# A change to a kernel

A Trainium2 kernel in Tile for eight cores. Each change is traced through the code before it is run; then its result is given, and at the end why.

## The inputs

From the reference program:

~~~python
kernel_name = 'mk_seq_postln_d1_jaxref_r8_1b7d3c'
_drawn_inputs = setup_float32
def setup_float32(seed: int=0):
    np.random.seed(seed)
    _w = jnp.asarray
    def _L0_attn_setup():
        import jax, jax.numpy as jnp
        import numpy as np
        H, P, N, DM = (32, 64, 64, 128)
        DI = H * P
        TH = H * (N // 2)
        DPROJ = 2 * DI + 2 * N + H + TH + H
        def _rms(x, w, eps=1e-05):
            return x * jax.lax.rsqrt(jnp.mean(x * x, -1, keepdims=True) + eps) * w
        key = jax.random.key(0)
        ks = jax.random.split(key, 5)
        return {'u': jax.random.normal(ks[0], (2, 256, DM), jnp.float32), 'in_proj_w': jax.random.normal(ks[1], (DPROJ, DM), jnp.float32) * (1.0 / np.sqrt(DM)), 'dt_bias': jax.random.normal(ks[2], (H,), jnp.float32), 'A_log': jnp.log(jax.random.uniform(ks[3], (H,), jnp.float32, 1.0, 16.0)), 'D': jnp.ones((H,), jnp.float32), 'B_norm_w': jnp.ones((N,), jnp.float32), 'C_norm_w': jnp.ones((N,), jnp.float32), 'B_bias': jnp.ones((H, N), jnp.float32), 'C_bias': jnp.ones((H, N), jnp.float32), 'norm_w': jnp.ones((DI,), jnp.float32), 'out_proj_w': jax.random.normal(ks[4], (DM, DI), jnp.float32) * (1.0 / np.sqrt(DI))}
    _L0_attn_in = _L0_attn_setup()
    def _L0_ffn_setup():
        import jax, jax.numpy as jnp
        import numpy as np
        TOP_K = 2
        CAP_FACTOR = 1.25
        MIN_CAPACITY = 4
        key = jax.random.key(0)
        k1, k2, k3, k4 = jax.random.split(key, 4)
        B, T, C, E = (8, 256, 128, 8)
        x = jax.random.normal(k1, (B, T, C), dtype=jnp.float32)
        w_g = jax.random.normal(k2, (E, C), dtype=jnp.float32) * 0.02
        c_fc = jax.random.normal(k3, (E, C, 4 * C), dtype=jnp.float32) * 0.02
        c_proj = jax.random.normal(k4, (E, 4 * C, C), dtype=jnp.float32) * 0.02
        return {'x': x, 'w_g': w_g, 'c_fc': c_fc, 'c_proj': c_proj}
    _L0_ffn_in = _L0_ffn_setup()
    _d = {'L0_attn_u': _L0_attn_in['u'], 'L0_attn_in_proj_w': _L0_attn_in['in_proj_w'], 'L0_attn_dt_bias': _L0_attn_in['dt_bias'], 'L0_attn_A_log': _L0_attn_in['A_log'], 'L0_attn_D': _L0_attn_in['D'], 'L0_attn_B_norm_w': _L0_attn_in['B_norm_w'], 'L0_attn_C_norm_w': _L0_attn_in['C_norm_w'], 'L0_attn_B_bias': _L0_attn_in['B_bias'], 'L0_attn_C_bias': _L0_attn_in['C_bias'], 'L0_attn_norm_w': _L0_attn_in['norm_w'], 'L0_attn_out_proj_w': _L0_attn_in['out_proj_w'], 'L0_ffn_w_g': _L0_ffn_in['w_g'], 'L0_ffn_c_fc': _L0_ffn_in['c_fc'], 'L0_ffn_c_proj': _L0_ffn_in['c_proj']}
    _x0 = _d['L0_attn_u']
    _d['L0_attn_u'] = jax.random.normal(jax.random.fold_in(jax.random.key(0), 1), (8, 256, 128), dtype=_x0.dtype)
    del _x0
    return _d
def setup_float32(seed=0):
    import zlib
    import numpy as np
    out = dict(_drawn_inputs(seed))
    spreads = {'L0_attn_D': (1.0, 0.6),
     'L0_attn_B_norm_w': (1.0, 0.6),
     'L0_attn_C_norm_w': (1.0, 0.6),
     'L0_attn_B_bias': (1.0, 0.6),
     'L0_attn_C_bias': (1.0, 0.6),
     'L0_attn_norm_w': (1.0, 0.2)}
    factors = {'L0_ffn_w_g': 3.229, 'L0_ffn_c_fc': 3.105, 'L0_ffn_c_proj': 2.85}
    for name, (base, spread) in spreads.items():
        noise = np.random.default_rng([zlib.crc32(name.encode()), seed]).standard_normal(out[name].shape)
        drawn = base * np.exp(spread * noise) if base else spread * noise
        out[name] = jnp.asarray(drawn.astype(out[name].dtype))
    for name, factor in factors.items():
        out[name] = (out[name] * factor).astype(out[name].dtype)
    return out
def setup_inputs():
    return {k: jnp.asarray(v).astype(jnp.bfloat16) for k, v in setup_float32(0).items()}
~~~

## The kernel

This version passes the check below.

~~~python
import numpy as np
import ml_dtypes
import concourse.bass as bass
import concourse.tile as tile
from concourse import mybir
BF = mybir.dt.bfloat16
F16 = mybir.dt.float16
F32 = mybir.dt.float32
F32R = mybir.dt.float32r
ACT = mybir.ActivationFunctionType
OP = mybir.AluOpType
AX = mybir.AxisListType
MAGIC = 12582912.0
INV2PI = float(np.float32(1.0 / (2.0 * np.pi)))
TWOPI = 6.2831845
CAP = 640.0
def input_shard_spec():
    return {"L0_attn_u": (("core_a", "core_b", "hbm"), None, None)}
def _constants():
    s = np.arange(128)[:, None]
    t = np.arange(128)[None, :]
    c = np.zeros((128, 6, 128), np.float32)
    c[:, 0] = s == t
    c[:, 1] = -(s == t).astype(np.float32)
    c[:, 2] = s <= t
    c[:, 3] = s < t
    c[:, 4] = np.where(s > t, -1e30, 0.0)
    c[:, 5, 0:32] = (s % 32) == np.arange(32)[None, :]
    h = np.arange(128)
    c[:, 5, 32:40] = (h[:, None] // 4) == np.arange(8)[None, :]
    c[:, 5, 40:44] = (h[:, None] % 4) == np.arange(4)[None, :]
    return c.reshape(128, 768).astype(ml_dtypes.bfloat16)
def kernel(tc, ins, outs):
    nc = tc.nc
    u = ins["L0_attn_u"]
    W = ins["L0_attn_in_proj_w"]
    out = outs[0]
    cst_d = nc.inline_tensor(_constants(), name="kcst")
    ltm = np.zeros((8, 8, 2, 2, 8), np.float32)
    low = (np.arange(8)[None, :] < np.arange(8)[:, None])[:, :, None]
    ltm[:, :, 0, 0] = ltm[:, :, 1, 1] = low
    ltm[:, :, 1, 0] = 1.0
    lt_d = nc.inline_tensor(ltm.reshape(8, 256), name="klt")
    pid = nc.sync.partition_id()
    from contextlib import ExitStack
    es = ExitStack()
    with es:
        es.enter_context(nc.allow_non_contiguous_dma(reason="small parameter layouts"))
        P = es.enter_context(tc.tile_pool(name="const", bufs=1))
        WK = es.enter_context(tc.tile_pool(name="work", bufs=2))
        RO = es.enter_context(tc.tile_pool(name="ropool", bufs=5))
        EP = es.enter_context(tc.tile_pool(name="epool", bufs=4))
        MP = es.enter_context(tc.tile_pool(name="mpool", bufs=3))
        PS = bass.MemoryType.PSUM
        pre = ExitStack()
        psP = pre.enter_context(tc.tile_pool(name="psP", bufs=3, space=PS))
        psQ = pre.enter_context(tc.tile_pool(name="psQ", bufs=1, space=PS))
        psD = pre.enter_context(tc.tile_pool(name="psD", bufs=2, space=PS))
        es.enter_context(tc.manual_schedule())
        def tP(): return psP.tile([128, 512], F32, name="tP", tag="P")
        def tD(): return psD.tile([128, 2, 512], F32, name="tD", tag="D")
        mm = nc.tensor.matmul
        V = nc.vector
        S = nc.scalar
        G = nc.gpsimd
        SY = nc.sync
        EXPSET = "natural_log_exp_and_others"
        SILUSET = "silu_and_others"
        S.preload_act_table_set(EXPSET)
        uT = P.tile([128, 256], BF, name="uT")
        wT = P.tile([128, 1216], BF, name="wT")
        un = P.tile([128, 2, 128], BF, name="un")
        cst = P.tile([128, 6, 128], BF, name="cst")
        SY.dma_start_transpose(out=wT[:], in_=W[4096:5312, :])
        SY.dma_start_transpose(out=uT[:], in_=u[0, :, :])
        SY.dma_start(out=un[:], in_=u[0, :, :].rearrange("(b p) d -> p b d", p=128))
        SY.dma_start(out=cst[:], in_=cst_d[:, :].rearrange("p (c f) -> p c f", c=6))
        dtb = P.tile([1, 32], BF, name="dtb")
        S.dma_start(out=dtb[:], in_=ins["L0_attn_dt_bias"][:].unsqueeze(0))
        prm = P.tile([32, 2], BF, name="prm")
        S.dma_start(out=prm[:, 0:1], in_=ins["L0_attn_A_log"][:].rearrange("(h o) -> h o", o=1))
        prow = P.tile([25, 128], BF, name="prow")
        bc32 = P.tile([32, 4, 32], BF, name="bc32")
        for k, nm in enumerate(("L0_attn_B_norm_w", "L0_attn_C_norm_w")):
            G.dma_start(out=prow[24:25, 64 * k:64 * k + 64], in_=ins[nm][:].unsqueeze(0))
        G.dma_start(out=bc32[:, 0:2, :], in_=ins["L0_attn_B_bias"][:, :].rearrange("h (c j) -> h c j", c=2))
        G.dma_start(out=bc32[:, 2:4, :], in_=ins["L0_attn_C_bias"][:, :].rearrange("h (c j) -> h c j", c=2))
        wxz = P.tile([128, 2, 2048], BF, name="wxz", tag="A8")
        wxT, wzT = wxz[:, 0], wxz[:, 1]
        SY.dma_start_transpose(out=wxT, in_=W[2048:4096, :])
        SY.dma_start_transpose(out=wzT, in_=W[0:2048, :])
        SY.dma_start(out=prow[16:24, :], in_=ins["L0_ffn_w_g"][:, :])
        SY.dma_start(out=prow[0:16, :], in_=ins["L0_attn_norm_w"][:].rearrange("(c p) -> c p", p=128))
        SY.dma_start(out=prm[:, 1:2], in_=ins["L0_attn_D"][:].rearrange("(h o) -> h o", o=1))
        woT = P.tile([128, 16, 128], BF, name="woT", tag="C4")
        SY.dma_start_transpose(out=woT[:], in_=ins["L0_attn_out_proj_w"][:, :])
        u2 = P.tile([128, 2, 128], BF, name="u2")
        lt = P.tile([128, 256], F32, name="lt", tag="av")
        cpj = P.tile([128, 32, 128], BF, name="cpj")
        I = cst[:, 0, :]
        NI = cst[:, 1, :]
        UT = cst[:, 2, :]
        UTS = cst[:, 3, :]
        NEG = cst[:, 4, :]
        onesb = P.tile([128, 256], BF, name="onesb")
        V.memset(onesb[:], 1.0)
        zerob = P.tile([128, 128], BF, name="zerob")
        V.memset(zerob[:], 0.0)
        onesf = P.tile([32, 256], F32, name="onesf")
        V.memset(onesf[:], 1.0)
        hpi = P.tile([128, 1], F32, name="hpi")
        V.memset(hpi[:], 1.5707963)
        cbias = P.tile([128, 1], F32, name="cbias")
        V.memset(cbias[:], 1e-5)
        arl = P.tile([128, 2, 8, 256], BF, name="arl")
        ones2 = float(np.array([0x3F803F80], np.uint32).view(np.float32)[0])
        G.memset(arl[:].rearrange("p k h t -> p (k h t)").bitcast(F32), ones2)
        xpad = P.tile([128, 2, 16, 3, 64], F32R, name="xpad")
        G.memset(xpad[:, :, :, 1, :].bitcast(F32), 0.0)
        om = P.tile([32, 257], F32, name="om")
        V.memset(om[:, 256:257], 0.0)
        irep = P.tile([128, 4, 4, 32], BF, name="irep")
        nih = P.tile([128, 128], F16, name="nih")
        G.tensor_copy(nih[:], NI)
        G.tensor_copy(irep[:], I.rearrange("p (c j) -> p c j", c=4).unsqueeze(2).to_broadcast([128, 4, 4, 32]))
        wBC = P.tile([128, 4, 4, 32], BF, name="wBC")
        V.tensor_copy(wBC[:], wT[:, 0:128].rearrange("p (c j) -> p c j", c=4).unsqueeze(2).to_broadcast([128, 4, 4, 32]))
        def warm(t, n):
            for _ in range(n):
                mm(t, lhsT=zerob[:], rhs=onesb[:].unsqueeze(1).to_broadcast([128, 2, 256]), start=True, stop=True)
        trig = P.tile([128, 8, 2, 256], F16, name="trig")
        xd = P.tile([128, 2, 2048], F16, name="xd")
        sz = P.tile([128, 16, 256], F32, name="sz")
        yw = P.tile([128, 16, 384], F32R, name="yw")
        angt, krt = {}, {}
        def ang(p):
            ps = angt[p] = tP()[:]
            for j in range(2):
                hg = 2 * p + j
                for w in range(2):
                    mm(ps[:, 256 * j:256 * j + 256], lhsT=wT[:, 160 + 128 * hg:288 + 128 * hg], rhs=cuh[:, w], start=(j + w == 0), stop=(w == 1), skip_group_check=True)
        def kround(p):
            kr = krt[p] = WK.tile([128, 512], F16, name="kr", tag="kr")
            V.tensor_scalar(kr[:], angt[p], MAGIC, MAGIC, op0=OP.add, op1=OP.subtract)
        def nk(p):
            for j in range(2):
                mm(angt[p][:, 256 * j:256 * j + 256], lhsT=nih[:], rhs=krt[p][:, 256 * j:256 * j + 256], start=False, stop=True, skip_group_check=True)
        def absf(p):
            V.tensor_scalar(angt[p].bitcast(mybir.dt.int32), angt[p].bitcast(mybir.dt.int32), 0x7FFFFFFF, None, op0=OP.bitwise_and)
        def sin(p):
            S.activation(trig[:, 2 * p:2 * p + 2, 0, :], angt[p].rearrange("p (j f) -> p j f", j=2), ACT.Sin, scale=TWOPI)
        def cos(p):
            S.activation(trig[:, 2 * p:2 * p + 2, 1, :], angt[p].rearrange("p (j f) -> p j f", j=2), ACT.Sin, scale=-TWOPI, bias=hpi[:])
        def xproj(t, b, k):
            mm(t, lhsT=uT[:, 128 * b:128 * b + 128], rhs=wxT[:, 512 * k:512 * k + 512], start=True, stop=True)
            return lambda: S.copy(xpad[:, b, 4 * k:4 * k + 4, 0:3:2, :], t.rearrange("p (a h f) -> p a h f", a=4, h=2))
        def xdmul0(lo, hi):
            G.tensor_tensor(xd[:, :, 128 * lo:128 * hi].rearrange("p b (a h f) -> p (b a) h f", h=2, f=64) if hi - lo == 1 else
                            xd[:, :, 128 * lo:128 * hi].rearrange("p b (a h f) -> p b a h f", h=2, f=64),
                            xpad[:, :, lo, 0:3:2, :].bitcast(F32) if hi - lo == 1 else xpad[:, :, lo:hi, 0:3:2, :].bitcast(F32),
                            dgT[:, :, 2 * lo:2 * hi].unsqueeze(3).to_broadcast([128, 2, 2, 64]) if hi - lo == 1 else
                            dgT[:, :, 2 * lo:2 * hi].rearrange("p b (a h) -> p b a h", h=2).unsqueeze(4).to_broadcast([128, 2, hi - lo, 2, 64]),
                            op=OP.mult)
        def xdmul(b, k):
            a = 4 * k
            G.tensor_tensor(xd[:, b, 128 * a:128 * a + 512].rearrange("p (a h f) -> p a h f", a=4, h=2),
                            xpad[:, b, a:a + 4, 0:3:2, :].bitcast(F32),
                            dgT[:, b, 2 * a:2 * a + 8].rearrange("p (a h) -> p a h", h=2).unsqueeze(3).to_broadcast([128, 4, 2, 64]),
                            op=OP.mult)
        def zproj(q):
            t = tD()
            for j in range(4):
                mm(t[:, j // 2, 256 * (j % 2):256 * (j % 2) + 256], lhsT=wzT[:, 128 * (4 * q + j):128 * (4 * q + j) + 128],
                   rhs=uT[:], start=True, stop=True)
            return lambda: S.activation(sz[:, 4 * q:4 * q + 4].rearrange("p (b a) f -> p b (a f)", b=2), t[:], ACT.Silu)
        def wo(k):
            G.tensor_tensor(yw[:, 4 * k:4 * k + 4, 0:128], woT[:, 4 * k:4 * k + 4, :],
                            nwp[:, 4 * k:4 * k + 4].unsqueeze(2).to_broadcast([128, 4, 128]), op=OP.mult)
        ros, bbs, pcs, qss = {}, {}, {}, {}
        def bias(hg, cs=(0, 1, 2, 3), on_act=False):
            if 0 in cs:
                bbs[hg] = MP.tile([128, 4, 256], F16, name="bb", tag="bb")
            bb = bbs[hg]
            for c in cs:
                if on_act:
                    S.activation(bb[:, c], bn[:, c], ACT.Identity, bias=bia[:, c, hg:hg + 1])
                else:
                    G.tensor_scalar(bb[:, c], bn[:, c], 1.0, bia[:, c, hg:hg + 1], op0=OP.mult, op1=OP.add)
        def rope_a(hg):
            pc = pcs[hg] = WK.tile([128, 4, 256], F16, name="pc", tag="pc")
            V.tensor_tensor(pc[:], bbs[hg][:], trig[:, hg, 1].unsqueeze(1).to_broadcast([128, 4, 256]), op=OP.mult)
        def qs_(hg):
            qs = qss[hg] = WK.tile([128, 4, 256], F16, name="qs", tag="qs")
            V.tensor_tensor(qs[:], bbs[hg][:], trig[:, hg, 0].unsqueeze(1).to_broadcast([128, 4, 256]), op=OP.mult)
        def ro_(hg, eng=G):
            qs = qss[hg]
            ro = ros[hg] = RO.tile([128, 4, 256], F16, name="ro", tag="ro")
            pc = pcs[hg]
            (G if 3 <= hg < 7 else V).tensor_tensor(ro[:, 0:4:2], pc[:, 0:4:2], qs[:, 1:4:2], op=OP.subtract)
            eng.tensor_tensor(ro[:, 1:4:2], qs[:, 0:4:2], pc[:, 1:4:2], op=OP.add)
        def rope_b(hg, eng=G):
            qs_(hg)
            ro_(hg, eng)
        warm(tP()[:], 9)
        psd = tP()
        mm(psd[0:32, 0:256], lhsT=wT[:, 128:160], rhs=uT[:], start=True, stop=False)
        mm(psd[0:32, 0:256], lhsT=dtb[:], rhs=onesb[0:1, :], start=False, stop=True)
        mm(psd[0:32, 256:512], lhsT=wT[:, 1184:1216], rhs=uT[:], start=True, stop=True)
        av = P.tile([32, 512], F32, name="av", tag="avv")
        prawt = tD()
        praw = [prawt[:, 0], prawt[:, 1]]
        for c in range(4):
            mm(praw[c // 2][:, 256 * (c % 2):256 * (c % 2) + 256],
               lhsT=wBC[:, c].rearrange("p g j -> p (g j)"), rhs=uT[:], start=True, stop=True)
        prf = P.tile([32, 3], F32, name="prf")
        S.activation(prf[:, 0:1], prm[:, 0:1], ACT.Exp)
        sq = P.tile([128, 4, 256], BF, name="sq")
        S.activation(av[:], psd[0:32, :], ACT.Abs)
        S.activation(sq[:, 0:2].rearrange("p b f -> p (b f)"), praw[0], ACT.Square)
        S.activation(av[:], av[:], ACT.Exp, scale=-1.0)
        S.activation(av[:], av[:], ACT.Ln, bias=1.0)
        S.activation(sq[:, 2:4].rearrange("p b f -> p (b f)"), praw[1], ACT.Square)
        xt = tD()
        ps = tP()
        mm(ps[:, 0:128], lhsT=un[:, 0, :], rhs=UT, start=True, stop=True)
        mm(ps[:, 128:256], lhsT=un[:, 0, :], rhs=onesb[:, 0:128], start=True, stop=False)
        mm(ps[:, 128:256], lhsT=un[:, 1, :], rhs=UT, start=False, stop=True)
        cuh = P.tile([128, 2, 256], F16, name="cuh")
        V.tensor_scalar(cuh[:, 0], ps[:, 0:256], INV2PI, None, op0=OP.mult)
        V.scalar_tensor_tensor(cuh[:, 1], ps[:, 0:256], INV2PI, cuh[:, 0], op0=OP.mult, op1=OP.subtract)
        pms = tP()
        ang(0)
        warm(xt[:, 0], 2)
        kround(0)
        lam = P.tile([32, 256], F32, name="lam")
        V.scalar_tensor_tensor(lam[:], psd[0:32, 256:512], 0.0, av[:, 256:512], op0=OP.min, op1=OP.subtract)
        dt = P.tile([32, 256], F32, name="dt")
        V.scalar_tensor_tensor(dt[:], psd[0:32, 0:256], 0.0, av[:, 0:256], op0=OP.max, op1=OP.add)
        S.activation(lam[:], lam[:], ACT.Exp)
        for k in range(2):
            for c in range(2):
                mm(pms[:, 256 * k:256 * k + 256], lhsT=onesb[:, 0:128], rhs=sq[:, 2 * k + c], start=(c == 0), stop=(c == 1))
        rst = P.tile([128, 2, 256], F32, name="rst")
        S.activation(rst[:].rearrange("p k f -> p (k f)"), pms[:], ACT.Ln, bias=cbias[:], scale=1.0 / 256.0)
        S.activation(rst[:], rst[:], ACT.Exp, scale=-0.5)
        la = P.tile([32, 256], F32, name="la")
        V.tensor_scalar(la[:], dt[:], prf[:, 0:1], -1.0, op0=OP.mult, op1=OP.mult)
        gam = P.tile([32, 256], F32, name="gam")
        V.tensor_tensor(gam[:], lam[:], dt[:], op=OP.mult)
        V.tensor_tensor(om[:, 0:256], dt[:], gam[:], op=OP.subtract)
        cc = P.tile([32, 256], F32, name="cc")
        V.scalar_tensor_tensor(cc[:], gam[:], 1e-18, om[:, 1:257], op0=OP.max, op1=OP.add)
        S.activation(cc[:], cc[:], ACT.Ln)
        cl = P.tile([32, 2, 256], F32, name="cl")
        V.tensor_tensor_scan(cl[:, 0], onesf[:], la[:], 0.0, op0=OP.mult, op1=OP.add)
        ang(1)
        ang(2)
        psm = psQ.tile([128, 512], F32, name="psm")
        psb = psm[:].bitcast(BF)
        nc.tensor.transpose(psb[:, 0:25], prow[:], I[0:25, 0:25])
        pT = P.tile([128, 25], BF, name="pT")
        V.tensor_copy(pT[:], psb[:, 0:25])
        x00 = xproj(xt[:, 0], 0, 0)
        x10 = xproj(xt[:, 1], 1, 0)
        nk(0)
        for c in range(4):
            mm(psm[:, 16 + c:17 + c], lhsT=irep[:, c].rearrange("p g j -> p (g j)"),
               rhs=pT[:, 24:25], start=True, stop=True)
        V.tensor_tensor(cl[:, 1], cc[:], cl[:, 0], op=OP.subtract)
        nwgf = P.tile([128, 25], F32, name="nwgf")
        V.tensor_copy(nwgf[:], pT[:])
        nwp, wgf = nwgf[:, 0:16], nwgf[:, 16:24]
        nwf = P.tile([128, 4], F32, name="nwf")
        V.tensor_copy(nwf[:], psm[:, 16:20])
        bn = P.tile([128, 4, 256], F16, name="bn")
        def bnorm(c):
            V.scalar_tensor_tensor(bn[:, c], praw[c // 2][:, 256 * (c % 2):256 * (c % 2) + 256],
                                   nwf[:, c:c + 1], rst[:, c // 2], op0=OP.mult, op1=OP.mult)
        bbc = P.tile([32, 64], F32, name="bbc")
        qc = P.tile([32, 1], F32, name="qc")
        V.scalar_tensor_tensor(bbc[:], bc32[:, 0:2, :].rearrange("h c j -> h (c j)"), 1.0,
                               bc32[:, 2:4, :].rearrange("h c j -> h (c j)"), op0=OP.mult, op1=OP.mult, accum_out=qc[:])
        bsel = P.tile([32, 4, 4, 32], BF, name="bsel")
        G.tensor_tensor(bsel[:], bc32[:].unsqueeze(2).to_broadcast([32, 4, 4, 32]),
                        cst[0:32, 5, 40:44].unsqueeze(1).unsqueeze(3).to_broadcast([32, 4, 4, 32]), op=OP.mult)
        identf = P.tile([128, 128], F32, name="identf")
        G.tensor_copy(identf[:], I)
        identh = P.tile([128, 128], F16, name="identh")
        G.tensor_copy(identh[:], I)
        spl = P.tile([32, 2, 3, 256], BF, name="spl")
        r1 = P.tile([32, 2, 256], F32, name="r1")
        for k in range(2):
            X = G
            X.tensor_copy(spl[:, k, 0], cl[:, k])
            X.tensor_tensor(r1[:, k], cl[:, k], spl[:, k, 0], op=OP.subtract)
            X.tensor_copy(spl[:, k, 1], r1[:, k])
            X.tensor_tensor(spl[:, k, 2], r1[:, k], spl[:, k, 1], op=OP.subtract)
        DR = es.enter_context(tc.tile_pool(name="dram", bufs=1, space=bass.MemoryType.DRAM))
        scr = [DR.tile([32, 3, 256], BF, name="scr%d" % k) for k in range(2)]
        for k in range(2):
            SY.dma_start(out=scr[k][:], in_=spl[:, k])
        for k in range(2):
            for g in range(4):
                SY.dma_start(out=arl[32 * g + 3 * k:32 * g + 3 * k + 3, 1 - k],
                             in_=scr[k][g:32:4].rearrange("h r t -> r h t"))
        AL, AR = arl[:, 0], arl[:, 1]
        S.preload_act_table_set(SILUSET)
        x00()
        x10()
        sin(0)
        for c in range(4):
            mm(psm[:, 32 + 8 * c:40 + 8 * c], lhsT=bsel[:, c].rearrange("p g j -> p (g j)"), rhs=cst[0:32, 5, 32:40], start=True, stop=True)
        bnorm(0)
        bia = P.tile([128, 4, 8], F32, name="bia")
        V.tensor_copy(bia[:].rearrange("p c h -> p (c h)"), psm[:, 32:64])
        bnorm(1)
        z0 = zproj(0)
        kround(1)
        nk(1)
        z0()
        bnorm(2)
        bnorm(3)
        absf(0)
        sin(1)
        cos(0)
        bias(0)
        kround(2)
        warm(psm[:], 3)
        z1 = zproj(1)
        nk(2)
        absf(1)
        z1()
        sin(2)
        xt = tD()
        xproj(xt[:, 0], 0, 1)
        xproj(xt[:, 1], 1, 1)
        def xcopy(b):
            V.tensor_copy(xpad[:, b, 4:8, 0:3:2, :], xt[:, b].rearrange("p (a h f) -> p a h f", a=4, h=2))
        xcopy(0)
        cos(1)
        ang(3)
        kround(3)
        xcopy(1)
        z2 = zproj(2)
        nk(3)
        absf(2)
        pbb = psm[:].bitcast(BF)
        nc.tensor.transpose(pbb[0:64, 128:160], bc32[:, 0:2, :].rearrange("h c j -> h (c j)"), I[0:32, 0:32])
        nc.tensor.transpose(pbb[0:64, 160:192], bc32[:, 2:4, :].rearrange("h c j -> h (c j)"), I[0:32, 0:32])
        bT = P.tile([64, 2, 32], BF, name="bT")
        V.tensor_copy(bT[:].rearrange("p a h -> p (a h)"), pbb[0:64, 128:192])
        bnS = P.tile([64, 3, 256], F16, name="bnS")
        for c in range(2):
            r = slice(32 * c, 32 * c + 32)
            G.tensor_copy(bnS[r, 0:2], bn[r, c:4:2])
        G.tensor_tensor(bnS[:, 2], bnS[:, 0], bnS[:, 1], op=OP.mult)
        z2()
        sin(3)
        cos(2)
        rope_a(0)
        bias(1)
        absf(3)
        qs_(0)
        ro_(0, V)
        z3 = zproj(3)
        pq = tP()
        for n, l in enumerate((bT[:, 1, :], bT[:, 0, :], onesb[0:64, 0:32])):
            mm(pq[0:32, 0:256], lhsT=l, rhs=bnS[:, n], start=(n == 0), stop=(n == 2))
        z3()
        cos(3)
        bias(2)
        V.tensor_copy(prf[:, 1:2], prm[:, 1:2])
        dg = P.tile([32, 256], F32, name="dg")
        V.scalar_tensor_tensor(dg[:], pq[0:32, 0:256], qc[:], om[:, 1:257], op0=OP.add, op1=OP.mult)
        V.tensor_scalar(dg[:], dg[:], -1.0, prf[:, 1:2], op0=OP.mult, op1=OP.add)
        warm(psm[:], 6)
        S.preload_act_table_set(EXPSET)
        pre.close()
        psS = es.enter_context(tc.tile_pool(name="psS", bufs=2, space=PS, reuse_waits="tile"))
        psA = es.enter_context(tc.tile_pool(name="psA", bufs=2, space=PS, reuse_waits="tile"))
        psY = es.enter_context(tc.tile_pool(name="psY", bufs=1, space=PS, reuse_waits="tile"))
        psC = es.enter_context(tc.tile_pool(name="psC", bufs=1, space=PS, reuse_waits="tile"))
        def tS(): return psS.tile([128, 2, 512], F32, name="tS", tag="S")
        def tA(): return psA.tile([128, 512], F32, name="tA", tag="A")
        def tY(): return psY.tile([128, 512], F32, name="tY", tag="Y")
        def tC(): return psC.tile([128, 512], F32, name="tC", tag="C")
        ets, sps, yos = {}, {}, {}
        def e_mms(n):
            hg = n // 2
            pas = [tA(), tA()]
            eas[n] = pas
            for lo, w in ((0, 256), (256, 128)):
                for j in range(2):
                    g = 2 * (n % 2) + j
                    r = slice(32 * g, 32 * g + 6)
                    a = 0 if lo == 0 else 128
                    mm(pas[j][:, lo:lo + w], lhsT=AL[r, hg, a:a + 128], rhs=AR[r, hg, a:256], start=(lo == 0), stop=False,
                       tile_position=(32 * g, 0), skip_group_check=True)
                yield
        def e_exp(n):
            pas = eas.pop(n)
            et = EP.tile([128, 2, 384], F32, name="et", tag="et")
            for j in range(2):
                mm(pas[j][:, 0:384].rearrange("p (a t) -> p a t", a=3)[:, 0:3:2, :], lhsT=I,
                   rhs=NEG.unsqueeze(1).to_broadcast([128, 2, 128]), start=False, stop=True, skip_group_check=True)
                S.activation(et[:, j], pas[j][:, 0:384], ACT.Exp)
            ets[n] = et
        def s_mms(n):
            ro = ros[n // 2]
            sp = sps[n] = tS()
            for a, lo in ((0, 0), (128, 256)):
                for c in range(2):
                    for j in range(2):
                        g = 2 * (n % 2) + j
                        r = slice(32 * g, 32 * g + 32)
                        mm(sp[:, j, lo:lo + 256 - a], lhsT=ro[r, c, a:a + 128], rhs=ro[r, 2 + c, a:256], start=(c == 0), stop=(c == 1),
                           tile_position=(32 * g, 0))
                    yield
        def earg(n):
            for _ in e_mms(n):
                pass
            e_exp(n)
        def score(n):
            for _ in s_mms(n):
                pass
        def both(ns, ne):
            s_, e_ = s_mms(ns), e_mms(ne)
            for _ in s_:
                next(e_, None)
            e_exp(ne)
        eas = {}
        mts = {}
        def mmul_v(n):
            mt = mts[n] = MP.tile([128, 2, 384], F32R, name="mt", tag="mt")
            V.tensor_tensor(mt[:], sps.pop(n)[:, :, 0:384], ets.pop(n)[:], op=OP.mult)
        def mmul_p(n):
            mt = mts.pop(n)
            yo = yos[n] = (tA if n in (14, 15) else tY)()[:, 0:256]
            for j in range(2):
                mm(yo, lhsT=xpad[:, 0, n, j:j + 2, :].rearrange("p a f -> p (a f)"), rhs=mt[:, j, 0:256], start=(j == 0), stop=False)
                mm(yo[:, 128:256], lhsT=xpad[:, 1, n, j:j + 2, :].rearrange("p a f -> p (a f)"), rhs=mt[:, j, 256:384], start=False, stop=False)
            for b in range(2):
                mm(yo[:, 128 * b:128 * b + 128], lhsT=xd[:, b, 128 * n:128 * n + 128], rhs=identh[:], start=False, stop=(b == 1))
        def gate(n):
            V.tensor_tensor(yw[:, n, 128:384].rearrange("p (i t) -> p i t", i=2), yos.pop(n).rearrange("p (t i) -> p i t", i=2),
                            sz[:, n, :].rearrange("p (t i) -> p i t", i=2), op=OP.mult)
        def og(n):
            v = yw[:, n, :].rearrange("p (a f) -> p a f", a=3)
            mm(acc[:, 0:256], lhsT=v[:, 1, :], rhs=yw[:, n, 0:256], start=False, stop=(n == 15), skip_group_check=True)
            mm(acc[:, 256:512], lhsT=v[:, 2, :], rhs=v[:, 0:3:2, :], start=False, stop=(n == 15), skip_group_check=True)
        score(0)
        earg(0)
        pdg = tY()
        for b in range(2):
            nc.tensor.transpose(pdg[:, 32 * b:32 * b + 32], dg[:, 128 * b:128 * b + 128], identf[0:32, 0:32])
        rope_a(1)
        dgT = P.tile([128, 2, 32], F32, name="dgT")
        V.tensor_copy(dgT[:].rearrange("p b h -> p (b h)"), pdg[:, 0:64])
        xdmul0(0, 1)
        mmul_v(0)
        def xhalf(k, b, tile, hot=0):
            t = tile()[:]
            warm(t, hot)
            mm(t, lhsT=uT[:, 128 * b:128 * b + 128], rhs=wxT[:, 512 * k:512 * k + 512], start=True, stop=True)
            S.copy(xpad[:, b, 4 * k:4 * k + 4, 0:3:2, :], t.rearrange("p (a h f) -> p a h f", a=4, h=2))
        rope_b(1, V)
        for lo in (1, 2, 3):
            xdmul0(lo, lo + 1)
        wo(0)
        xhalf(2, 0, tC, 1)
        xhalf(2, 1, tY, 1)
        earg(1)
        score(1)
        rope_a(2)
        bias(3, on_act=True)
        xdmul(0, 1)
        xdmul(1, 1)
        for n in range(10):
            mmul_p(n)
            if n < 2:
                earg(n + 2)
            if n == 0:
                acc = tC()
                mm(acc[:], lhsT=zerob[:], rhs=cuh[:].bitcast(BF), start=True, stop=False, skip_group_check=True)
            if n >= 2:
                both(n + 2, n + 3)
            else:
                score(n + 2)
            if n > 0:
                og(n - 1)
            if n == 1:
                earg(4)
            if n == 8:
                xhalf(3, 0, tA)
            mmul_v(n + 1)
            gate(n)
            hg = n // 2 + 2
            if n % 2 == 0:
                rope_b(hg)
                if hg + 2 < 8:
                    bias(hg + 2, (0, 1), True)
            else:
                rope_a(hg + 1)
                if hg + 2 < 8:
                    bias(hg + 2, (2, 3), True)
            if n in (3, 5, 9):
                xdmul(int(n == 5), 2 if n < 8 else 3)
            if n in (1, 7):
                wo({1: 1, 7: 2}[n])
            if n == 9:
                cfc = P.tile([128, 8, 512], BF, name="cfc", tag="A8")
                SY.dma_start(out=u2[:], in_=u[0, :, :].rearrange("(p i) d -> p i d", i=2))
                SY.dma_start(out=lt[:], in_=lt_d[bass.ds(pid, 1), :].to_broadcast([128, 256]))
                SY.dma_start(out=cfc[:], in_=ins["L0_ffn_c_fc"][:, :, :].rearrange("e c f -> c e f"))
                SY.dma_start(out=cpj[:], in_=ins["L0_ffn_c_proj"][:, :, :].rearrange("e (k p) d -> p (e k) d", p=128))
        mmul_p(10)
        xhalf(3, 1, tA)
        og(9)
        for _ in zip(s_mms(12), s_mms(13)):
            pass
        earg(13)
        mmul_v(11)
        gate(10)
        rope_b(7)
        xdmul(1, 3)
        wo(3)
        mmul_p(11)
        og(10)
        earg(14)
        score(14)
        mmul_v(12)
        gate(11)
        mmul_v(13)
        mmul_p(12)
        gate(12)
        earg(15)
        score(15)
        og(11)
        mmul_v(14)
        mmul_p(13)
        gate(13)
        og(12)
        mmul_v(15)
        mmul_p(14)
        gate(14)
        og(13)
        mmul_p(15)
        gate(15)
        og(14)
        og(15)
        x1 = P.tile([128, 2, 128], F32, name="x1")
        x1Tf = P.tile([128, 2, 128], F32, name="x1Tf")
        x1T = P.tile([128, 2, 128], F16, name="x1T")
        oh = P.tile([128, 2, 2, 8], BF, name="oh")
        pp = P.tile([128, 2, 2], F32, name="pp")
        jk = P.tile([128, 2, 128], F32, name="jk")
        ss = P.tile([128, 2], F32, name="ss")
        av4 = acc[:].rearrange("p (i a f) -> p i a f", i=2, a=2)
        for i in range(2):
            V.scalar_tensor_tensor(jk[:, i], av4[:, i, 1], 1.0, identf[:], op0=OP.mult, op1=OP.mult, accum_out=ss[:, i:i + 1])
        S.activation(ss[:], ss[:], ACT.Ln, bias=cbias[:], scale=1.0 / 2048.0)
        S.activation(ss[:], ss[:], ACT.Exp, scale=-0.5)
        rr = P.tile([128, 2, 128], F32, name="rr")
        for i in range(2):
            V.scalar_tensor_tensor(rr[:, i], av4[:, i, 0], ss[:, i:i + 1], u2[:, i, :], op0=OP.mult, op1=OP.add)
        def layernorm(src, dst, nm):
            st = P.tile([128, 2, 6], F32, name="st" + nm)
            mv = P.tile([128, 2, 2], F32, name="mv" + nm)
            rs = P.tile([128, 2], F32, name="rs" + nm)
            for i in range(2):
                V.bn_stats(st[:, i], src[:, i])
            for i in range(2):
                V.bn_aggr(mv[:, i], st[:, i])
            S.activation(rs[:], mv[:, :, 1], ACT.Ln, bias=cbias[:])
            S.activation(rs[:], rs[:], ACT.Exp, scale=-0.5)
            for i in range(2):
                V.tensor_scalar(dst[:, i], src[:, i], mv[:, i, 0:1], rs[:, i:i + 1], op0=OP.subtract, op1=OP.mult)
        warm(tS()[:, 0, :], 12)
        layernorm(rr, x1, "a")
        pt = tY()
        for i in range(2):
            nc.tensor.transpose(pt[:, 128 * i:128 * i + 128], x1[:, i, :], identf[:])
        pt2 = tA()
        for i in range(2):
            nc.tensor.transpose(pt2[:, 128 * i:128 * i + 128], x1[:, i, :], identf[:])
        S.copy(x1T[:].rearrange("p i t -> p (i t)"), pt[:, 0:256])
        V.tensor_copy(x1Tf[:].rearrange("p i t -> p (i t)"), pt2[:, 0:256])
        x1Tv = x1T[:].rearrange("p i t -> p (i t)")
        hss, pes = {}, {}
        def up(e):
            hs = hss[e] = RO.tile([128, 4, 256], F16, name="hs", tag="ro")
            ph = tS()
            for k in range(4):
                mm(ph[:, k // 2, 256 * (k % 2):256 * (k % 2) + 256], lhsT=cfc[:, e, 128 * k:128 * k + 128], rhs=x1Tv, start=True, stop=True)
            hr = WK.tile([128, 4, 256], F16, name="hr", tag="pc" if e % 2 else "qs")
            S.activation(hr[:].rearrange("p (a b) f -> p a (b f)", a=2), ph[:], ACT.Relu)
            return lambda: (G if e in (2, 4) else V).tensor_tensor(hs[:], hr[:], hr[:], op=OP.mult)
        def down(e):
            if e not in pes:
                t = {0: tA, 2: tA, 3: tA, 4: tY, 5: tY, 6: tA, 7: tC}[e]()
                if e < 6:
                    pes[e | 1] = t[:, 256:512]
                pes[e & 6 if e < 6 else e] = t[:, 0:256]
            for i in range(2):
                for k in range(4):
                    mm(pes[e][:, 128 * i:128 * i + 128], lhsT=hss[e][:, k, 128 * i:128 * i + 128], rhs=cpj[:, 4 * e + k, :], start=(k == 0), stop=(k == 3))
        def combine(e):
            for i in range(2):
                V.scalar_tensor_tensor(x1[:, i, :], pes[e][:, 128 * i:128 * i + 128], we[:, i, e:e + 1], x1[:, i, :], op0=OP.mult, op1=OP.add)
        sqs = {}
        sqs[0] = up(0)
        pl = tC()
        for i in range(2):
            mm(pl[:, 8 * i:8 * i + 8], lhsT=x1Tf[:, i, :], rhs=wgf, start=True, stop=True)
        sqs[1] = up(1)
        lg = pl[:, 0:16].rearrange("p (i e) -> p i e", i=2)
        m8 = P.tile([128, 2, 8], F32, name="m8")
        for i in range(2):
            V.max(m8[:, i], lg[:, i])
        for i in range(2):
            V.tensor_scalar(oh[:, i, 0, :], lg[:, i], m8[:, i, 0:1], None, op0=OP.is_equal)
        for i in range(2):
            V.scalar_tensor_tensor(oh[:, i, 1, :], lg[:, i], m8[:, i, 1:2], oh[:, i, 0, :], op0=OP.is_ge, op1=OP.subtract)
        sqs[0]()
        pr_ = tC()
        ohf = [oh[:, i].rearrange("p k e -> p (k e)") for i in range(2)]
        for i in range(2):
            mm(pr_[:, 48:64], lhsT=onesb[:, 0:128], rhs=oh[:, i, 0, :].unsqueeze(1).to_broadcast([128, 2, 8]), start=(i == 0), stop=(i == 1))
        for i in range(2):
            mm(pr_[:, 64:80], lhsT=onesb[:, 0:128], rhs=ohf[i], start=(i == 0), stop=(i == 1))
        mm(pr_[:, 16:32], lhsT=UTS, rhs=ohf[0], start=True, stop=False)
        mm(pr_[:, 16:32], lhsT=UTS, rhs=ohf[1], start=False, stop=True)
        mm(pr_[:, 32:48], lhsT=UTS, rhs=ohf[0], start=True, stop=False)
        mm(pr_[:, 32:48], lhsT=UTS, rhs=ohf[1], start=False, stop=False)
        mm(pr_[:, 32:48], lhsT=I, rhs=ohf[0], start=False, stop=True)
        cnt = P.tile([128, 32], F32, name="cnt")
        V.tensor_copy(cnt[:], pr_[:, 48:80])
        cnts = P.tile([128, 8, 32], F32, name="cnts")
        with tc.collective(replica_groups=[list(range(8))], shared_outs=[cnts[:]], sems=1) as co:
            (recv,) = co.sems
            inc = co.remote_dma_broadcast_einops(cnts[:], cnt[:], remote_sem=recv, repeat="R p f -> S p R f")
            co.wait_inc(recv, inc, acquire=[cnts[:]])
        sqs[1]()
        lrk = P.tile([128, 2, 16], F32, name="lrk")
        V.tensor_copy(lrk[:].rearrange("p i k -> p (i k)"), pr_[:, 16:48])
        e1 = P.tile([128, 3, 2], F32, name="e1")
        V.tensor_tensor(e1[:, 0], m8[:, :, 1], m8[:, :, 0], op=OP.subtract)
        cw = P.tile([128, 256], F32, name="cw")
        base = P.tile([128, 16], F32, name="base")
        wv = P.tile([128, 2, 2, 8], F32, name="wv")
        ohp = P.tile([128, 2, 2, 8], F32, name="ohp")
        we = P.tile([128, 2, 8], F32, name="we")
        def weights():
            V.tensor_tensor(cw[:], cnts[:].rearrange("p c k -> p (c k)"), lt[:], op=OP.mult)
            V.tensor_reduce(base[:].rearrange("p (k e) -> p k e", k=2), cw[:].rearrange("p (c k s e) -> p k e c s", c=8, k=2, s=2), axis=AX.XY, op=OP.add)
            V.tensor_tensor(lrk[:], lrk[:], base[:].unsqueeze(1).to_broadcast([128, 2, 16]), op=OP.add)
            V.scalar_tensor_tensor(wv[:].rearrange("p i k e -> p (i k e)"), lrk[:].rearrange("p i k -> p (i k)"), CAP,
                                   ohp[:].rearrange("p i k e -> p (i k e)"), op0=OP.is_lt, op1=OP.mult)
            V.tensor_tensor(we[:], wv[:, :, 0, :], wv[:, :, 1, :], op=OP.add)
        cts = EP.tile([128, 3, 2, 128], F32, name="cts", tag="et")
        csum = EP.tile([128, 3, 2, 128], F32, name="csum", tag="et")
        def scaled(e, k):
            for i in range(2):
                S.activation(cts[:, k, i, :], pes[e][:, 128 * i:128 * i + 128], ACT.Copy, scale=we[:, i, e:e + 1])
        sqs[2] = up(2)
        S.activation(e1[:, 1], e1[:, 0], ACT.Exp)
        sqs[2]()
        V.tensor_scalar(e1[:, 2], e1[:, 1], 1.0, None, op0=OP.add)
        V.reciprocal(pp[:, :, 0], e1[:, 2])
        V.tensor_tensor(pp[:, :, 1], pp[:, :, 0], e1[:, 1], op=OP.mult)
        V.tensor_tensor(ohp[:].rearrange("p i k e -> p (i k) e"), oh[:].rearrange("p i k e -> p (i k) e"),
                        pp[:].rearrange("p i k -> p (i k)").unsqueeze(2).to_broadcast([128, 4, 8]), op=OP.mult)
        weights()
        sqs[3] = up(3)
        down(0)
        sqs[4] = up(4)
        sqs[4]()
        down(1)
        sqs[3]()
        sqs[5] = up(5)
        sqs[6] = up(6)
        sqs[7] = up(7)
        sqs[5]()
        sqs[6]()
        combine(0)
        down(3)
        down(2)
        sqs[7]()
        down(5)
        down(4)
        scaled(2, 0)
        combine(1)
        down(6)
        down(7)
        scaled(5, 1)
        scaled(4, 2)
        combine(3)
        G.tensor_tensor(csum[:, 0], cts[:, 0], cts[:, 1], op=OP.add)
        G.tensor_tensor(csum[:, 1], csum[:, 0], cts[:, 2], op=OP.add)
        combine(6)
        combine(7)
        V.tensor_tensor(x1[:], x1[:], csum[:, 1], op=OP.add)
        ob = P.tile([128, 2, 128], BF, name="ob")
        layernorm(x1, ob, "b")
        every = [P.tile([128, 8, 256], BF, name="every%d" % h, tag=("C4", "A8")[h]) for h in range(2)]
        obf = ob[:].rearrange("p i d -> p (i d)")
        with tc.collective(replica_groups=[list(range(8))], shared_outs=[every[0][:], every[1][:]], sems=2) as co:
            for h in range(2):
                hp = slice(64 * h, 64 * h + 64)
                inc = co.remote_dma_broadcast_einops(every[h][hp], obf[hp], remote_sem=co.sems[h], repeat="R p f -> S p R f")
            for h in range(2):
                co.wait_inc(co.sems[h], inc, acquire=[every[h][:]])
        for h in range(2):
            (SY, S)[h].dma_start(out=out.rearrange("r (p i) d -> p r (i d)", i=2)[64 * h:64 * h + 64], in_=every[h][64 * h:64 * h + 64])
~~~

## The check

Each version is built for the chip and then run in the instruction-level simulator with its race detector on. The run must end, and the outputs must be finite and agree with the reference within bounds. A version can fail by a data race, a semaphore race, a deadlock, NaN or inf, wrong values, a read of memory that it has not written, or a refusal by the build. The simulator fills memory that was never written with NaN and refuses most reads of bytes that still belong to an earlier tile. Tile gives a tile its slot at its first write; tiles of one tag take their slots in the order in which the code first writes them, while other ready work may be reordered; a deadlock over slots is found when the kernel is built.

## Change 1, to the kernel above

~~~diff
--- before.py
+++ after.py
@@ -531,20 +531,20 @@
         mmul_v(12)
         gate(11)
         mmul_v(13)
+        mmul_v(14)
         mmul_p(12)
         gate(12)
         earg(15)
         score(15)
         og(11)
-        mmul_v(14)
+        mmul_v(15)
         mmul_p(13)
+        mmul_p(14)
         gate(13)
+        gate(14)
+        mmul_p(15)
         og(12)
-        mmul_v(15)
-        mmul_p(14)
-        gate(14)
         og(13)
-        mmul_p(15)
         gate(15)
         og(14)
         og(15)
@@ -594,13 +594,16 @@
                 mm(ph[:, k // 2, 256 * (k % 2):256 * (k % 2) + 256], lhsT=cfc[:, e, 128 * k:128 * k + 128], rhs=x1Tv, start=True, stop=True)
             hr = WK.tile([128, 4, 256], F16, name="hr", tag="pc" if e % 2 else "qs")
             S.activation(hr[:].rearrange("p (a b) f -> p a (b f)", a=2), ph[:], ACT.Relu)
-            return lambda: (G if e in (2, 4) else V).tensor_tensor(hs[:], hr[:], hr[:], op=OP.mult)
+            return lambda: (G if e in (1, 3) else V).tensor_tensor(hs[:], hr[:], hr[:], op=OP.mult)
         def down(e):
             if e not in pes:
-                t = {0: tA, 2: tA, 3: tA, 4: tY, 5: tY, 6: tA, 7: tC}[e]()
-                if e < 6:
-                    pes[e | 1] = t[:, 256:512]
-                pes[e & 6 if e < 6 else e] = t[:, 0:256]
+                t = {0: tA, 1: tA, 2: tA, 3: tY, 4: tY, 5: tC, 6: tS, 7: tS}[e]()
+                if e == 6:
+                    pes[6], pes[7] = t[:, 0, 0:256], t[:, 1, 0:256]
+                else:
+                    pes[e] = t[:, 0:256]
+                    if e in (0, 1, 4):
+                        pes[{0: 2, 1: 5, 4: 3}[e]] = t[:, 256:512]
             for i in range(2):
                 for k in range(4):
                     mm(pes[e][:, 128 * i:128 * i + 128], lhsT=hss[e][:, k, 128 * i:128 * i + 128], rhs=cpj[:, 4 * e + k, :], start=(k == 0), stop=(k == 3))
@@ -664,39 +667,39 @@
                 S.activation(cts[:, k, i, :], pes[e][:, 128 * i:128 * i + 128], ACT.Copy, scale=we[:, i, e:e + 1])
         sqs[2] = up(2)
         S.activation(e1[:, 1], e1[:, 0], ACT.Exp)
-        sqs[2]()
         V.tensor_scalar(e1[:, 2], e1[:, 1], 1.0, None, op0=OP.add)
         V.reciprocal(pp[:, :, 0], e1[:, 2])
         V.tensor_tensor(pp[:, :, 1], pp[:, :, 0], e1[:, 1], op=OP.mult)
         V.tensor_tensor(ohp[:].rearrange("p i k e -> p (i k) e"), oh[:].rearrange("p i k e -> p (i k) e"),
                         pp[:].rearrange("p i k -> p (i k)").unsqueeze(2).to_broadcast([128, 4, 8]), op=OP.mult)
+        sqs[2]()
+        down(0)
+        sqs[3] = up(3)
+        sqs[3]()
+        sqs[4] = up(4)
         weights()
-        sqs[3] = up(3)
-        down(0)
-        sqs[4] = up(4)
+        sqs[5] = up(5)
+        down(2)
         sqs[4]()
+        sqs[6] = up(6)
+        sqs[5]()
         down(1)
-        sqs[3]()
-        sqs[5] = up(5)
-        sqs[6] = up(6)
         sqs[7] = up(7)
-        sqs[5]()
+        down(4)
+        down(3)
+        combine(0)
         sqs[6]()
-        combine(0)
-        down(3)
-        down(2)
+        combine(2)
+        down(5)
         sqs[7]()
-        down(5)
-        down(4)
-        scaled(2, 0)
-        combine(1)
+        scaled(1, 0)
+        scaled(4, 1)
         down(6)
+        scaled(3, 2)
         down(7)
-        scaled(5, 1)
-        scaled(4, 2)
-        combine(3)
         G.tensor_tensor(csum[:, 0], cts[:, 0], cts[:, 1], op=OP.add)
         G.tensor_tensor(csum[:, 1], csum[:, 0], cts[:, 2], op=OP.add)
+        combine(5)
         combine(6)
         combine(7)
         V.tensor_tensor(x1[:], x1[:], csum[:, 1], op=OP.add)
~~~

### Trace

1. The diff, in order.
 - Attention tail: `mmul_v(14)` and `mmul_v(15)` move up, `mmul_p(14)`, `mmul_p(15)` and `gate(14)` move before `og(12)` (tags `mt`, `S`, `et`, `Y`, `A`).
 - `up`: the square goes to G for e in (1, 3), formerly (2, 4).
 - `down`: a new table and pairing of PSUM tiles over `tA`, `tY`, `tS`; `tC` is no longer taken.
 - Expert phase: new order of `up`, `sqs`, `down`, `weights`, `combine`; `scaled` now takes experts 1, 4, 3 into `cts` planes 0, 1, 2.

2. `mt` has three slots (`mpool`, `bufs=3`). `mmul_v(14)` now precedes `mmul_p(12)`, so are there four live tiles? mt12, mt13 and mt14 are live. mt14 takes the slot of mt11, whose reader `mmul_p(11)` is issued well above, and mt15 takes that of mt12, with `mmul_p(12)` issued before `mmul_v(15)`. Three live at most, each waiting only on TensorE work already queued.

3. Operands of the moved multiplies. `mmul_v(14)` pops `sps[14]` and `ets[14]`; `earg(14)` and `score(14)` stand before `mmul_v(12)`. `mmul_v(15)` comes after `earg(15)` and `score(15)`. Both dictionary keys exist.

4. Can the tail's queues cross?
 - VectorE: v12, gate11, v13, v14, gate12, v15, gate13, gate14, gate15.
 - TensorE: e14, s14, p12, e15, s15, og11, p13, p14, p15, og12, og13, og14, og15.
 - s14 reuses the `S` slot of s12 and waits for v12, which needs only s12 and et12. v14 waits for s14. p12 needs `tY` from gate11, which is before v13. s15 needs v13.
 - p13 needs `tY` from gate12, which waits for p12. v15 needs s15, et15 and p12, all ahead of p13 on TensorE. p15 needs v15, which waits for nothing after s15.
 Every edge points backwards, so no cycle forms.

5. `A` tag, two slots: e15 takes both, and its exponentials on ScalarE free them. yo14 takes the first, yo15 the second, `pt2` the first after gate14, `down(0)` the second after gate15, `down(1)` the first after the copy to `x1Tf`. The order of first writes is the code's order. `mmul_p(15)` writes no bank that gate13 or gate14 reads: yo13 is in `tY`, yo14 in the other `tA`.

6. `og` reads: `og(12)` reads `yw[:, 12]` after `gate(12)`, `og(13)` after `gate(13)`, `og(14)` after `gate(14)`, and `og(15)` after `gate(15)`. Sixteen terms go into `acc`, and the one with n == 15 is still last. The sum is complete.

7. G as the square's engine: `hr` and `hs` are fp16 tiles of `WK` and `RO`, both in SBUF, so the ban on GPSIMD reaching PSUM is respected. `sqs[1]()` is issued after the collective block. If a Pool instruction waits there for the counts, does this hang? The counts come from `cnt`, copied out of `pr_` on VectorE; `oh` and `pr_` need expert 0's `up` in queue order but not hs1. Each core's send therefore precedes any need for sqs1, so that costs delay only. The inside of `tc.collective` is not printed.

8. `hr` slots, two per tag. Even experts on `qs`: hr4 waits for sqs0, hr6 for sqs2. Odd on `pc`: hr5 waits for sqs1, hr7 for sqs3. In the new text sqs2 and sqs3 precede `up(6)` and `up(7)`; sqs0 and sqs1 precede everything. All closed.

9. `hs` slots, five in `RO`. First writes are in order 0 to 7. hs0 to hs4 take the slots of old `ro` tiles, long read. hs5 replaces hs0: `down(0)` is before `sqs[5]()`. hs6 replaces hs2: `down(2)` is before `sqs[6]()`. hs7 replaces hs1: `down(1)` is before `sqs[7]()`.

10. Does each `down(e)` follow its square? The order is down 0, 2, 1, 4, 3, 5, 6, 7. sqs0, sqs2, sqs1, sqs4 (before `up(6)`), sqs3, sqs5 (before `down(1)`), sqs6 and sqs7 each stand earlier. No matmul reads an unwritten `hs`.

11. The `pes` table by hand.
 - e=0: `tA`, columns 0:256, and `pes[2]` = 256:512.
 - e=2: found. e=1: `tA`, and `pes[5]` = the upper half.
 - e=4: `tY`, and `pes[3]` = the upper half. e=3 and e=5: found.
 - e=6: `tS`, with `pes[6]` in its bank 0 and `pes[7]` in its bank 1. e=7: found.
 Eight keys, disjoint columns, each output at most 128 columns of a bank.

12. Shared banks: does `start` in `down(2)` spoil `pes[0]`? The Trainium skill's PSUM page says `first_mm` clears bits over the bank and leaves data; every group finishes its k = 0..3 before the next starts, so no partial sum is open. Reads: `combine(0)` follows `down(2)`, `scaled(1, 0)` follows `down(5)`, `scaled(4, 1)` follows `down(3)`. Thus no matmul returns to those banks after a read begins. ScalarE `scaled(1)` and VectorE `combine(5)` share a bank; Tile serializes same-bank accesses by two engines.

13. `S` tag in the expert phase: ph0 to ph7 alternate two slots, freed by Relu. The `down(6)` tile follows ph7 and takes ph6's slot, after relu6. relu6 waits for sqs2 and relu7 for sqs3, neither of which depends on `down(6)`. `tY` for `down(4)` needs `pt` released by the `x1T` copy, already needed by `up(0)`.

14. Queue cycle in this phase? VectorE: sqs2, weights, sqs4, sqs5, combine0, sqs6, combine2, sqs7. TensorE: up2, down0, up3, up4, up5, down2, up6, down1, up7, down4, down3, down5, down6, down7. sqs5 waits for down0, combine0 for down2, sqs6 for down2 and relu6, sqs7 for down1 and relu7; down5 waits for sqs5, down6 for sqs6. up6 needs relu4, which waits for sqs0. Again all backwards.

15. Sums: combine 0, 2, 5, 6, 7 plus scaled 1, 4, 3 cover eight experts once. `we` is written by `weights()` before the first reader, and `ohp` before `weights()`. `csum` adds planes 0, 1, 2, all written. `cts` and `csum` keep their order on tag `et`, over slots of et12 and et13, read by v12 and v13.

16. Weighing: no fault was met. The riskiest access is hs6 over hs2, written on VectorE once `down(2)` has read; `down(2)` standing before `sqs[6]()` lets that wait be met. The remaining doubt is the unprinted collective next to G's new work. The forecast is that it will pass.

Verdict before the run: it passes the check (chance of passing: 90 in 100).

### Result

The version passed the check.

## Why change 1 passed

A near version read memory that it had not written, or went out of bounds:

~~~text
concourse.bass_interp.WorkerFailure: Worker process crashed during simulation: 1 (exit code 1), 2 (exit code 1), 3 (exit code 1), 4 (exit code 1), 5 (exit code 1), 6 (exit code 1), 7 (exit code 1), 8 (exit code 1)
Worker 1 raised RuntimeError: Attempt to read data for psum tensor tY_1267 (id: 104) accessed memory that's potentially conflicting with
- tY_484 (line 385, id: 23)
(The other workers' errors are in this exception's `raised`, and on stderr.)
~~~

From that version to this one:

~~~diff
--- before.py
+++ after.py
@@ -603,6 +603,6 @@
                 else:
                     pes[e] = t[:, 0:256]
-                    if e in (0, 1, 3):
-                        pes[{0: 2, 1: 5, 3: 4}[e]] = t[:, 256:512]
+                    if e in (0, 1, 4):
+                        pes[{0: 2, 1: 5, 4: 3}[e]] = t[:, 256:512]
             for i in range(2):
                 for k in range(4):
~~~

The easiest place to break is the PSUM map in `down`, which hands out halves in call order. The change calls `down(4)` before `down(3)`, and `if e in (0, 1, 4):` with `4: 3` keeps it right: `down(4)` takes the `tY` tile, puts `pes[4]` in columns 0:256 and reserves 256:512 as `pes[3]`. `down(3)` then finds its key and writes that half, and `scaled(4, 1)` and `scaled(3, 2)` read written columns.

The near version had `3: 4` with the same calls. There `down(4)` took one `tY` tile and reserved nothing. `down(3)` found no key, took a second `tY`, wrote `pes[3]` and rebound `pes[4]` to that tile's columns 256:512. Expert 4's result stayed in the first tile, and `scaled(4, 1)` read a half that no matmul had written. That fits the message: `tY_1267` is read where `tY_484` still owns bytes. Likely `tY_1267` is the second tile and `tY_484` the one filled by `xhalf(2, 1, tY, 1)`, since later `tY` tiles write at most columns 0:256.

The deciding rule, from the check and the message, is that most reads of bytes still belonging to an earlier tile are refused.

On a chip. No chip run of this version is shown, and a pass in the simulator leaves that open.

The trace in hindsight. The forecast was right. Step 11 decided it together with the call order in step 10: walking `pes` in the order 0, 2, 1, 4, 3, 5, 6, 7 shows each reserved key filled before its reader. 

Step 16 named hs6 over hs2 as the riskiest access; the near version's run shows the half reservation was the fragile place, which step 11 had closed. Step 7 left the unprinted collective as a doubt. The default `wait_inc` holds no engine and later uses of `cnts` wait, so expert 1's square on Pool is not held by that declaration; the simulator run also ended.

To carry over. When calls that lazily allocate shared PSUM halves are reordered, replay the dictionary in the new call order: the first caller of each pair must reserve the partner's half, and no later call may rebind a key already written.
